# A change to a kernel

A Trainium2 kernel in raw Bass. Each change is traced through the code before it is run; then its result is given, and at the end why.

## The inputs

From the reference program:

~~~python
kernel_name = 'mk_decoder_postln_d4_seqx_r4_2c54ce'
~~~

The reference program's inputs, by name, type and shape:

~~~text
x: float32 [8, 256, 256]
ctx_1024: float32 [8, 120, 256]
fside_SxS2_0: float32 [256, 120]
mask_BxSxS2_ik1: int32 [8, 256, 120]
mask_BxS2_if0: int32 [8, 120]
L0_attn_Wq: float32 [256, 256]
L0_attn_bq: float32 [256]
L0_attn_Wk: float32 [256, 256]
L0_attn_bk: float32 [256]
L0_attn_Wv: float32 [256, 256]
L0_attn_bv: float32 [256]
L0_attn_Wo: float32 [256, 256]
L0_attn_bo: float32 [256]
L0_xattn_Wq: float32 [256, 256]
L0_xattn_bq: float32 [256]
L0_xattn_Wk: float32 [256, 256]
L0_xattn_bk: float32 [256]
L0_xattn_Wv: float32 [256, 256]
L0_xattn_bv: float32 [256]
L0_ffn_Wg: float32 [256, 8]
L0_ffn_W_in: float32 [8, 256, 1024]
L0_ffn_W_out: float32 [8, 512, 256]
L1_attn_w_lqkv: float32 [128, 384]
L1_attn_b_lqkv: float32 [384]
L1_attn_w_gqkv: float32 [128, 384]
L1_attn_b_gqkv: float32 [384]
L1_attn_w_comp: float32 [1024, 256]
L1_attn_b_comp: float32 [256]
L1_attn_w_lproj: float32 [128, 128]
L1_attn_b_lproj: float32 [128]
L1_attn_w_gproj: float32 [128, 128]
L1_attn_b_gproj: float32 [128]
L1_attn_w_gate: float32 [256, 2]
L1_attn_b_gate: float32 [2]
L1_xattn_WQ: float32 [16, 256, 16]
L1_xattn_WK: float32 [16, 256, 16]
L1_xattn_WV: float32 [16, 256, 16]
L1_xattn_WO: float32 [256, 256]
L1_ffn_weight: float32 [256, 256]
L1_ffn_bias: float32 [256]
L2_attn_proj_w: float32 [256, 768]
L2_attn_proj_b: float32 [768]
L2_attn_filter_time: float32 [2, 1, 512, 256]
L2_xattn_Wq: float32 [256, 256]
L2_xattn_bq: float32 [256]
L2_xattn_Wk: float32 [256, 256]
L2_xattn_bk: float32 [256]
L2_xattn_Wv: float32 [256, 256]
L2_xattn_bv: float32 [256]
L2_xattn_random_weights: float32 [256, 256]
L2_xattn_random_bias: float32 [256]
L2_ffn_router_W: float32 [256, 15]
L2_ffn_router_b: float32 [15]
L2_ffn_sW1: float32 [256, 256]
L2_ffn_sb1: float32 [256]
L2_ffn_sW2: float32 [256, 256]
L2_ffn_sb2: float32 [256]
L2_ffn_eW1: float32 [15, 256, 256]
L2_ffn_eb1: float32 [15, 256]
L2_ffn_eW2: float32 [15, 256, 256]
L2_ffn_eb2: float32 [15, 256]
L3_attn_Wq: float32 [256, 256]
L3_attn_bq: float32 [256]
L3_attn_Wk: float32 [256, 256]
L3_attn_bk: float32 [256]
L3_attn_Wv: float32 [256, 2048]
L3_attn_bv: float32 [2048]
L3_attn_gamma: float32 [256]
L3_attn_beta: float32 [256]
L3_xattn_Wq: float32 [256, 256]
L3_xattn_Wk: float32 [256, 256]
L3_xattn_Wv: float32 [256, 256]
L3_xattn_gq: float32 [16]
L3_xattn_bq: float32 [16]
L3_xattn_gk: float32 [16]
L3_xattn_bk: float32 [16]
L3_xattn_Wp: float32 [256, 256]
L3_xattn_bp: float32 [256]
L3_ffn_wqkv: float32 [2, 256, 1536]
L3_ffn_q_scale: float32 [2, 64]
L3_ffn_k_scale: float32 [2, 64]
L3_ffn_wo: float32 [2, 512, 256]
L3_ffn_ln_g: float32 [2, 256]
L3_ffn_ln_b: float32 [2, 256]
L3_ffn_w1: float32 [2, 256, 1364]
L3_ffn_b1: float32 [2, 1364]
L3_ffn_w2: float32 [2, 682, 256]
L3_ffn_b2: float32 [2, 256]
~~~

## The kernel

This version passes the check below. Parts that the changes do not touch are left out, as marked.

~~~python
from contextlib import ExitStack, contextmanager
import numpy as np
import concourse.bass as bass
from concourse import mybir
F32 = mybir.dt.float32
BF16 = mybir.dt.bfloat16
I32 = mybir.dt.int32
U32 = mybir.dt.uint32
ALU = mybir.AluOpType
ACT = mybir.ActivationFunctionType
AX = mybir.AxisListType
P = 128
B, L, D = 8, 256, 256
LC = 120
T = B * L
TILES = T // P
# ... lines 17 to 20 left out
KT = D // P
# ... lines 22 to 27 left out
    S = Names()
    S.x_copied = S.q_stored = sem("x_copied_or_q_stored")
    S.max_done = S.k_normed = sem("max_done_or_k_normed")
    S.probs_done = S.scalar_step = sem("probs_done_or_scalar_step")
    S.out_done = S.x_in_used = sem("out_done_or_x_in_used")
    S.out_stored = S.q_squared = sem("out_stored_or_q_squared")
    S.y_done = S.gate_stored = sem("y_done_or_gate_stored")
    S.residual_done = S.blank_done = sem("residual_done_or_blank_done")
    S.var_done = sem("var_done")
    S.rstd_done = sem("rstd_done")
    S.xT_done = sem("xT_done")
    S.vector_step = S.mu_done = sem("vector_step_or_mu_done")
    S.pool_step = sem("pool_step")
    S.aux_done = S.v_done = sem("aux_done_or_v_done")
    S.aux_stored = S.probsT_done = sem("aux_stored_or_probsT_done")
    S.hid_done = S.slots_loaded_0 = sem("hid_done_or_slots_loaded_0")
    S.hid_stored = S.slots_loaded_1 = sem("hid_stored_or_slots_loaded_1")
    S.x_normed = sem("x_normed")
    S.xT_stored = sem("xT_stored")
    S.stats_done = sem("stats_done")
    S.mean_done = sem("mean_done")
    S.y_added = S.gelu_done = sem("y_added_or_gelu_done")
    S.table_done = S.slots_loaded_2 = S.last_copied = sem("table_done_or_slots_loaded_2_or_last_copied")
    S.slot_done = S.k_stored = sem("slot_done_or_k_stored")
    S.hot_done = S.v_stored = sem("hot_done_or_v_stored")
    S.share_done = S.scores_done = sem("share_done_or_scores_done")
    S.shareT_done = S.oT_done = sem("shareT_done_or_oT_done")
    S.shareT_stored = S.oT_stored = sem("shareT_stored_or_oT_stored")
    S.row_turned = S.outT_stored = sem("row_turned_or_outT_stored")
    S.row_stored = S.out_turned = sem("row_stored_or_out_turned")
    S.inner_done = S.pair0_stored = sem("inner_done_or_pair0_stored")
    S.inner_stored = S.pair1_stored = sem("inner_stored_or_pair1_stored")
    S.back_summed = S.side_added = sem("back_summed_or_side_added")
    S.mid_stored = S.q_done = sem("mid_stored_or_q_done")
    S.mid_turned = S.k_done = sem("mid_turned_or_k_done")
    S.back_loaded_0 = S.sums_done = sem("back_loaded_0_or_sums_done")
    S.back_loaded_1 = S.k_squared = sem("back_loaded_1_or_k_squared")
    S.back_loaded_2 = S.q_summed = sem("back_loaded_2_or_q_summed")
    S.back_loaded_3 = S.k_summed = sem("back_loaded_3_or_k_summed")
    S.row_loaded_0 = S.rq_done = sem("row_loaded_0_or_rq_done")
    S.row_loaded_1 = S.rk_done = sem("row_loaded_1_or_rk_done")
    S.row_loaded_2 = S.q_rotated = sem("row_loaded_2_or_q_rotated")
    S.row_loaded_3 = S.gate_done = sem("row_loaded_3_or_gate_done")
    S.row_loaded_4 = S.xc_stored = sem("row_loaded_4_or_xc_stored")
    S.row_loaded_5 = S.sq_stored = sem("row_loaded_5_or_sq_stored")
    S.row_loaded_6 = S.spread_done = sem("row_loaded_6_or_spread_done")
    S.row_loaded_7 = S.root_done = sem("row_loaded_7_or_root_done")
    S.bias_loaded_0 = S.inverse_done = sem("bias_loaded_0_or_inverse_done")
    S.bias_loaded_1 = S.xc_scaled = sem("bias_loaded_1_or_xc_scaled")
    S.bias_loaded_2 = S.xn_stored = sem("bias_loaded_2_or_xn_stored")
    S.bias_loaded_3 = S.bias_added = sem("bias_loaded_3_or_bias_added")
    S.bias_loaded_4 = sem("bias_loaded_4")
    S.bias_loaded_5 = sem("bias_loaded_5")
    return S, [S.x_copied, S.bias_loaded_5], 52
def signals_of_odd_turns(sem):
    S = Names()
    S.qk_done = S.oT_stored = sem("odd_qk_done_or_oT_stored")
    S.q_stored = S.gk_done = sem("odd_q_stored_or_gk_done")
    S.k_stored = sem("odd_k_stored")
    S.v_done = sem("odd_v_done")
    S.v_stored = sem("odd_v_stored")
    S.scores_done = sem("odd_scores_done")
    S.max_done = S.gk_stored = sem("odd_max_done_or_gk_stored")
    S.probs_done = sem("odd_probs_done")
    S.probsT_done = sem("odd_probsT_done")
    S.probsT_stored = S.hid_done = sem("odd_probsT_stored_or_hid_done")
    S.out_done = sem("odd_out_done")
    S.y_done = sem("odd_y_done")
    S.residual_done = sem("odd_residual_done")
    S.var_done = S.k_normed = sem("odd_var_done_or_k_normed")
    S.rstd_done = S.q_squared = sem("odd_rstd_done_or_q_squared")
    S.xT_done = sem("odd_xT_done")
    S.vector_step = sem("odd_vector_step")
    S.scalar_step = S.back0_stored = sem("odd_scalar_step_or_back0_stored")
    S.pool_step = S.gv_done = sem("odd_pool_step_or_gv_done")
    S.aux_done = S.oT_done = sem("odd_aux_done_or_oT_done")
    S.aux_stored = S.gv_stored = sem("odd_aux_stored_or_gv_stored")
    S.hid_stored = S.back1_stored = sem("odd_hid_stored_or_back1_stored")
    S.x_normed = S.k_squared = sem("odd_x_normed_or_k_squared")
    S.side_added = sem("odd_side_added")
    S.xT_stored = sem("odd_xT_stored")
    S.q_done = S.cg_done = sem("odd_q_done_or_cg_done")
    S.k_done = S.cg_stored = sem("odd_k_done_or_cg_stored")
    S.q_rotated = S.pre_stats = sem("odd_q_rotated_or_pre_stats")
    S.q_turned = S.pre_mean = sem("odd_q_turned_or_pre_mean")
    S.stats_done = S.q_summed = sem("odd_stats_done_or_q_summed")
    S.mean_done = S.k_summed = sem("odd_mean_done_or_k_summed")
    S.y_added = S.rq_done = sem("odd_y_added_or_rq_done")
    S.sums_done = S.rk_done = sem("odd_sums_done_or_rk_done")
    S.spread_done = S.k_straight = sem("odd_spread_done_or_k_straight")
# ... lines 118 to 319 left out
def run_stages(nc, K, first, second, start):
    signals = K.S
    def program_of(a, b, engine):
        later = b(engine)
        for t, _ in enumerate(a(engine)):
# ... lines 325 to 377 left out
def mm(nc, out, pairs):
    for i, (lhsT, rhs) in enumerate(pairs):
        ins = nc.tensor.matmul(out, lhsT, rhs, start=(i == 0), stop=(i == len(pairs) - 1))
    return ins
def keep_busy(nc, K, bank, calls):
    for _ in range(calls):
        nc.tensor.matmul(bank[:, 0:P], K.ident[:], K.ident[:], start=True, stop=True)
# ... lines 385 to 566 left out
def softmax_scalar(nc, a, K, C, b, outT):
    S = K.S
    for u in range(C.units + LAG + 1 + 1):
        if u < C.units:
# ... lines 571 to 574 left out
            for n, (c, w, total) in enumerate(C.rows(u)):
# ... lines 576 to 585 left out
def softmax_vector(nc, v, K, C, b):
# ... lines 587 to 595 left out
    for u in range(C.units + LAG + 3 + 1):
        if u < C.units:
# ... lines 598 to 614 left out
            else:
                for n, (c, w, _) in enumerate(rows):
# ... lines 617 to 1167 left out
        yield
        for t in range(STEPS):
            if (b := at_step(t, 1, B)) is not None:
                store_qk(b)
            if (b := at_step(t - 1, 1, B)) is not None:
                c.exps(a, b)
            if (b := at_step(t - 4, 1, B)) is not None:
                c.store_x(a, b)
            yield
    def vector(v):
        def kept(b):
            nc.vector.tensor_scalar(keep[:, b % 2, :, :], mask[:, 2 * b:2 * b + 2, :], 0.0, None, ALU.not_equal
                                    ).then_inc(S.aux_stored, 1)
        def hide(b):
            v.wait_ge(S.scores_done, b + 1)
            v.wait_ge(S.aux_stored, b + 1)
            v.wait_ge(S.gate_done, b + 1)
            if b >= 2:
                v.wait_ge(S.probs_done, b - 1)
            nc.vector.tensor_tensor(hidden[:, b % 2, :, :],
                                    K.bank[c.SCORES][:, 0:2 * LC].rearrange("p (i k) -> p i k", i=2),
                                    keep[:, b % 2, :, :], ALU.mult).then_inc(S.side_added, 1)
            v.wait_ge(S.side_added, b + 1)
            nc.vector.tensor_tensor(hidden[:, b % 2, :, :], hidden[:, b % 2, :, :], gone[:, b % 2, :, :], ALU.add
                                    ).then_inc(S.hid_stored, 1)
            v.wait_ge(S.hid_stored, b + 1)
            c.maxima(v, b)
        weights_are_in(v, K, 1)
        v.wait_ge(K.mask_loaded, 16)
        yield
        for t in range(STEPS):
            if (b := at_step(t - 2, 1, B)) is not None:
                c.store_probs(v, b)
            if (b := at_step(t - 1, 1, B)) is not None:
                hide(b)
            if (b := at_step(t, 1, B)) is not None:
                if b >= 2:
                    v.wait_ge(S.hid_stored, b - 1)
                kept(b)
            if (b := at_step(t, 1, B)) is not None:
                c.store_values(v, b)
            if (b := at_step(t - 3, 1, B)) is not None:
                c.normalise(v, b)
            if (b := at_step(t - 2, 1, B)) is not None:
                c.residual(v, b)
            yield
    program = Names()
    program.sync, program.gpsimd, program.tensor, program.scalar, program.vector = sync, gpsimd, tensor, scalar, vector
    program.end = A.at
    return program
def linear_and_cross(nc, K):
    earlier = K.S
    first = linear_attention(nc, K)
    K.S_next = signals_after_linear(earlier)
    K.S = K.S_next
    second = cross_attention(nc, K, first, earlier)
    K.S = earlier
    run_stages(nc, K, first, second, 35)
def mixture_top2(nc, K):
    W, S, A = weights_of(K, 2), K.S, Arena(K)
    E, TOP, HT, RINGX, AHEAD = 8, 2, 4, 12, 12
    CAPACITY = -(-2 * T * 5 // (E * 4))
    EACH = CAPACITY // P
    assert CAPACITY == EACH * P
    ALL = TOP * TILES * E
    PARTS = [(e, first, n) for e in range(E) for first, n in ((0, 3), (3, EACH - 3))]
    GROUPED, RING = len(PARTS), 4
    WIDE, SLOTS, FAR = 3 * P, E * EACH, float(2 * TOP * T)
    padded = A(KT, 32)
    lT = A(GROUP)
    prob = A(TILES, E)
    best, where, wheref = A(TILES, 8), A(TILES, 8, dt=U32), A(TILES, 8)
    top, total = A(TILES), A(TILES)
    experts = A(E)
    hot, hot16 = A(TOP, TILES, E), A(TOP, TILES, E, dt=BF16)
    counts, run, keep = A(E, TOP, TILES), A(E, TOP, TILES), A(E, TOP, TILES)
    before16, ones16 = A(P, dt=BF16), A(P, dt=BF16)
    place, none, share = A(TOP, TILES), A(TOP, TILES), A(TOP, TILES)
    high, low, serial = A(TOP, TILES), A(TOP, TILES), A(TOP, TILES)
    numbers, lanes = A(SLOTS), A(P)
# ... lines 1248 to 1254 stand in the diff
    got = [K.weights[:, r * 2 * TOP * D:(r + 1) * 2 * TOP * D] for r in range(4)]
    assert PLACE[2] == 0 and 8 * TOP * D <= HIGH
    flat = "p e c i -> p (e c i)"
    tiles = [(q, i) for q in range(GROUPED) for i in range(PARTS[q][2])]
    tiles_before = [sum(n for _, _, n in PARTS[:q]) for q in range(GROUPED + 1)]
    STEPS = HT * (GROUPED + 2)
    back_loaded = [S.back_loaded_0, S.back_loaded_1, S.back_loaded_2, S.back_loaded_3]
    tokens_listed, backs_listed, low_done, entries_done = (S.slots_loaded_0, S.slots_loaded_1, S.slots_loaded_2,
                                                           S.bias_loaded_4)
    with turn(nc, K) as block:
        @block.sync
        def _(sp):
            follow_weights(sp, K, 2)
            for r in range(RING):
                sp.wait_ge(K.sent_top2[r], 16 * len(range(r, E * EACH, RING)))
            by_token = K.rows_back[0:TOP * T, :].rearrange("(b i p c) d -> b p i (c d)", b=B, i=2, p=P)
            for b in range(B):
                if b >= 4:
                    sp.wait_ge(S.back_summed, b - 3)
                sp.dma_start(got[b % 4].rearrange("p (i c) -> p i c", i=2), by_token[b]
                             ).then_inc(back_loaded[b % 4], 16)
        @block.gpsimd
        def _(p):
            nc.gpsimd.memset(padded, 0.0).then_inc(S.pool_step, 1)
            nc.gpsimd.iota(experts, pattern=[[1, E]], base=0, channel_multiplier=0,
                           allow_small_or_imprecise_dtypes=True)
            nc.gpsimd.memset(ones16, 1.0)
            nc.gpsimd.memset(before16, 1.0).then_inc(S.pool_step, 1)
            nc.gpsimd.memset(keep, 1.0).then_inc(S.pool_step, 1)
            p.wait_ge(S.pool_step, 3)
            nc.gpsimd.affine_select(out=before16, in_=before16, compare_op=ALU.is_gt, fill=0.0, base=0,
                                    pattern=[[1, P]], channel_multiplier=-1)
            nc.gpsimd.memset(keep[:, :, 0, 0:1], 0.0)
            nc.gpsimd.iota(numbers, pattern=[[1, SLOTS]], base=0, channel_multiplier=0,
                           allow_small_or_imprecise_dtypes=True)
            nc.gpsimd.iota(lanes, pattern=[[1, P]], base=0, channel_multiplier=0,
                           allow_small_or_imprecise_dtypes=True)
            for c in range(TOP):
                ins = nc.gpsimd.iota(serial[:, c, :], pattern=[[TOP * P, TILES]], base=c + 1, channel_multiplier=TOP,
                                     allow_small_or_imprecise_dtypes=True)
            ins.then_inc(S.pool_step, 1)
            def gather(j):
                if j >= RINGX:
                    p.wait_ge(S.row_stored, j - RINGX + 1)
                nc.gpsimd.indirect_dma_start(xt[:, j % RINGX, :], None, K.x_routed,
                                             bass.IndirectOffsetOnAxis(ap=token[:, j:j + 1], axis=0),
                                             bounds_check=T - 1, oob_is_err=False).then_inc(K.gathered[j // 2 % (RINGX // 2)], 16)
            p.wait_ge(K.x_routed_stored, 16 * B)
            p.wait_ge(K.back_cleared, 16)
            p.wait_ge(tokens_listed, 1)
            for j in range(AHEAD):
                gather(j)
            p.wait_ge(backs_listed, 1)
            for j in range(SLOTS):
                if j + AHEAD < SLOTS:
                    gather(j + AHEAD)
                r = j % RING
                p.wait_ge(S.out_stored, j + 1)
                nc.gpsimd.indirect_dma_start(K.rows_back, bass.IndirectOffsetOnAxis(ap=back[:, j:j + 1], axis=0), y[:, r, :],
                                             None, bounds_check=TOP * T - 1, oob_is_err=False).then_inc(K.sent_top2[r], 16)
            for b in range(B):
                batch_power(nc, p, K, tail, b)
        @block.tensor
        def _(pe):
            def turn_row(j):
                pe.wait_ge(K.gathered[j // 2 % (RINGX // 2)], 32 * (j // RINGX + 1))
                if j >= 2:
                    pe.wait_ge(S.row_stored, j - 1)
                for k in range(KT):
                    ins = nc.tensor.transpose(K.bank[6 + j % 2][:, k * P:(k + 1) * P], xt[:, j % RINGX, k * P:(k + 1) * P],
                                              K.ident[:])
                ins.then_inc(S.row_turned, 1)
            def hidden(q, m):
                e, _, n = PARTS[q]
                at = HT * q + m
                if m == 0:
                    pe.wait_ge(S.row_stored, tiles_before[q + 1])
                if at >= 2:
                    pe.wait_ge(S.inner_stored, at - 1)
                for part in range(2):
                    c = (part * HT + m) * P
                    ins = mm(nc, K.bank[2 * (at % 2) + part][:, 0:n * P],
                             [(W["w_in"][:, e * KT + k, c:c + P], xT[:, q % 2, k, 0:n * P]) for k in range(KT)])
                ins.then_inc(S.inner_done, 1)
            def outer(j):
                q, i = tiles[j]
                e = PARTS[q][0]
                pe.wait_ge(S.inner_stored, HT * (q + 1))
                if j >= 2:
                    pe.wait_ge(S.out_stored, j - 1)
                mm(nc, K.bank[4 + j % 2][:, 0:D],
                   [(hT[:, q % 2, m, i * P:(i + 1) * P], W["w_out"][:, e * HT + m, :]) for m in range(HT)]
                   ).then_inc(S.out_done, 1)
            def sum_back(b):
                pe.wait_ge(back_loaded[b % 4], 16 * (b // 4 + 1))
                if b >= 4:
                    pe.wait_ge(S.residual_done, b - 3)
                back = got[b % 4].rearrange("p (i c d) -> p i c d", i=2, c=TOP)
                for i in range(2):
                    ins = mm(nc, K.bank[b % 4][:, i * D:(i + 1) * D], [(K.ident[:], back[:, i, c, :]) for c in range(TOP)])
                ins.then_inc(S.back_summed, 1)
            pe.wait_ge(S.gate_stored, 1)
            for g in range(GROUPS):
                ins = mm(nc, K.bank[0][32 * g:32 * g + 32, :],
                         [(padded[:, k, :], K.x_feat[:, k, g * GROUP:(g + 1) * GROUP]) for k in range(KT)])
            ins.then_inc(S.aux_done, 1)
            pe.wait_ge(S.aux_stored, 1)
# ... lines 1362 to 1381 stand in the diff
                q, m = divmod(t, HT)
                if q < GROUPED:
                    hidden(q, m)
                if 1 <= q <= GROUPED and m < PARTS[q - 1][2]:
                    outer(tiles_before[q - 1] + m)
# ... lines 1387 to 1392 stand in the diff
                if b >= 3:
                    if b >= 5:
                        pe.wait_ge(S.xT_stored, b - 4)
                    batch_turn(nc, pe, K, b - 3, 6 + (b - 3) % 2)
        @block.scalar
        def _(a):
            def store_row(j):
                q, i = tiles[j]
                a.wait_ge(S.row_turned, j + 1)
                if i == 0 and q >= 2:
                    a.wait_ge(S.inner_done, HT * (q - 1))
                nc.scalar.copy(xT[:, q % 2, :, i * P:(i + 1) * P],
                               K.bank[6 + j % 2][:, 0:D].rearrange("p (k t) -> p k t", k=KT)).then_inc(S.row_stored, 1)
            def gelus(q, m):
                n, at = PARTS[q][2] * P, HT * q + m
                a.wait_ge(S.inner_done, at + 1)
                if at >= 2:
                    a.wait_ge(S.inner_stored, at - 1)
                nc.scalar.activation(gelu[:, at % 2, 0:n], K.bank[2 * (at % 2)][:, 0:n], ACT.Gelu).then_inc(S.gelu_done, 1)
            a.wait_ge(S.max_done, 1)
            nc.scalar.activation(prob, prob, ACT.Exp).then_inc(S.probs_done, 1)
            for j in range(PARTS[0][2]):
                store_row(j)
            for t in range(HT * GROUPED):
                q, m = divmod(t, HT)
                gelus(q, m)
                if q + 1 < GROUPED and 1 <= m <= PARTS[q + 1][2]:
                    store_row(tiles_before[q + 1] + m - 1)
            for b in range(B):
                batch_store(nc.scalar.copy, a, K, b, 6 + b % 2)
        @block.vector
        def _(v):
            then = Chain(v, S.vector_step)
            weights_are_in(v, K, 2)
            v.wait_ge(S.pool_step, 1)
            nc.vector.tensor_copy(padded[:, :, 0:E], W["wg"]).then_inc(S.gate_stored, 1)
            v.wait_ge(S.aux_done, 1)
            nc.vector.tensor_copy(lT, K.bank[0][:, :]).then_inc(S.aux_stored, 1)
            v.wait_ge(S.aux_done, 2)
            logits = K.bank[1][:, :].rearrange("p (j g e) -> p g j e", j=GT, g=GROUPS)[:, :, :, 0:E]
            by_group = lambda x: x.rearrange("p (g j) e -> p g j e", g=GROUPS)
            then(nc.vector.tensor_reduce(top.rearrange("p (g j) -> p g j", g=GROUPS), logits, AX.X, ALU.max))
            nc.vector.tensor_tensor(by_group(prob), logits,
                                    top.rearrange("p (g j) -> p g j", g=GROUPS).unsqueeze(3).broadcast_to(
                                        [P, GROUPS, GT, E]), ALU.subtract).then_inc(S.max_done, 1)
            v.wait_ge(S.probs_done, 1)
            then(nc.vector.tensor_reduce(total, prob, AX.X, ALU.add))
            then(nc.vector.reciprocal(total, total))
            then(nc.vector.tensor_tensor(prob, prob, spread(total, E), ALU.mult))
            for i in range(TILES):
                ins = nc.vector.max(best[:, i, :], prob[:, i, :])
            then(ins)
            for i in range(TILES):
                ins = nc.vector.max_index(where[:, i, :], best[:, i, :], prob[:, i, :])
            then(ins)
            then(nc.vector.tensor_copy(wheref, where))
            v.wait_ge(S.pool_step, 4)
            for c in range(TOP):
                ins = nc.vector.tensor_tensor(hot[:, c, :, :], experts.unsqueeze(1).broadcast_to([P, TILES, E]),
                                              wheref[:, :, c:c + 1].broadcast_to([P, TILES, E]), ALU.is_equal)
            then(ins)
            nc.vector.tensor_copy(hot16, hot).then_inc(S.hot_done, 1)
            v.wait_ge(S.aux_done, 3)
            by_tile = "p (c i e) -> p e c i"
            then(nc.vector.tensor_copy(counts, K.bank[3][:, 0:ALL].rearrange(by_tile, c=TOP, i=TILES)))
            then(nc.vector.tensor_tensor_scan(run.rearrange(flat), keep.rearrange(flat), counts.rearrange(flat),
                                              0.0, ALU.mult, ALU.add))
            then(nc.vector.tensor_tensor(run, run, counts, ALU.subtract))
            then(nc.vector.tensor_tensor(run, K.bank[2][:, 0:ALL].rearrange(by_tile, c=TOP, i=TILES), run, ALU.add))
            for c in range(TOP):
                ins = nc.vector.tensor_tensor(hot[:, c, :, :], hot[:, c, :, :],
                                              run[:, :, c, :].rearrange("p e i -> p i e"), ALU.mult)
            then(ins)
            then(nc.vector.tensor_reduce(place, hot, AX.X, ALU.add))
            by_rank = lambda x: x[:, :, 0:TOP].rearrange("p i c -> p c i")
            then(nc.vector.tensor_scalar(none, place, float(CAPACITY), None, ALU.is_lt))
            then(nc.vector.tensor_tensor(share, none, by_rank(best), ALU.mult))
            then(nc.vector.tensor_tensor(total, share[:, 0, :], share[:, 1, :], ALU.add))
            then(nc.vector.tensor_scalar(total, total, 1e-9, None, ALU.max))
            then(nc.vector.reciprocal(total, total))
            then(nc.vector.tensor_tensor(share, share, total.unsqueeze(1).broadcast_to([P, TOP, TILES]), ALU.mult))
            far = float(2 * E * CAPACITY)
            then(nc.vector.tensor_scalar(none, none, -far, far, ALU.mult, ALU.add))
            then(nc.vector.tensor_tensor(place, place, none, ALU.add))
            then(nc.vector.scalar_tensor_tensor(out=place, in0=by_rank(wheref), scalar=float(CAPACITY), in1=place,
                                                op0=ALU.mult, op1=ALU.add))
            then(nc.vector.tensor_scalar(high, place, 1.0 / P, 0.5 / P - 0.5, ALU.mult, ALU.add))
            then(nc.vector.tensor_scalar(high, high, ROUND, None, ALU.add))
            then(nc.vector.tensor_scalar(high, high, ROUND, None, ALU.subtract))
# ... lines 1482 to 1510 stand in the diff
                if m == 0 and q >= 2:
                    v.wait_ge(S.out_done, tiles_before[q - 1])
                nc.vector.tensor_tensor(hT[:, q % 2, m, 0:n], K.bank[2 * (at % 2) + 1][:, 0:n], gelu[:, at % 2, 0:n],
                                        ALU.mult).then_inc(S.inner_stored, 1)
            def store_out(j):
                v.wait_ge(S.out_done, j + 1)
                if j >= RING:
                    v.wait_ge(K.sent_top2[j % RING], 16 * (j // RING))
                nc.vector.tensor_scalar(y[:, j % RING, :], K.bank[4 + j % 2][:, 0:D], listed[:, 1, j:j + 1], None,
                                        ALU.mult).then_inc(S.out_stored, 1)
            def add_back(b):
                x2 = K.x_tok[:, 2 * b:2 * b + 2, :]
                v.wait_ge(S.back_summed, b + 1)
                nc.vector.tensor_tensor(x2, x2, K.bank[b % 4][:, :].rearrange("p (i d) -> p i d", i=2), ALU.add
                                        ).then_inc(S.residual_done, 1)
            for t in range(STEPS):
                q, m = divmod(t, HT)
                if q < GROUPED:
                    store_inner(q, m)
                if 1 <= q <= GROUPED and m < PARTS[q - 1][2]:
                    store_out(tiles_before[q - 1] + m)
            for b in range(B + 1):
                if b < B:
                    add_back(b)
                    batch_statistics(nc, v, K, tail, b)
                if b:
                    batch_normalise(nc, v, K, tail, b - 1)
def causal_masks(nc, p, K, masks):
    for m, _ in masks:
        nc.gpsimd.memset(m, 0.0).then_inc(K.S.pool_step, 1)
    p.wait_ge(K.S.pool_step, len(masks))
    for m, kind in masks:
        sign = -1 if kind == "recent" else 1
        ins = nc.gpsimd.affine_select(out=m, in_=m, compare_op=ALU.is_ge, fill=MASKED, base=0,
                                      pattern=[[-sign, P]], channel_multiplier=sign)
        ins.then_inc(K.S.pool_step, 1)
    p.wait_ge(K.S.pool_step, 2 * len(masks))
    for m, kind in masks:
        if kind == "paired":
            nc.gpsimd.affine_select(out=m[:, 0:P // 2], in_=m[:, 0:P // 2], compare_op=ALU.is_gt, fill=MASKED,
                                    base=P // 2, pattern=[[0, P // 2]], channel_multiplier=-1)
def local_global_attention(nc, K):
    W, S, A = weights_of(K, 3), K.S, Arena(K)
    H, HD = 8, 16
    SPAN, LEAD = 12, 4
    UNITS, QUADS, EVENTS = GROUPS * SPAN, GROUPS * SPAN // 2, GROUPS * 3
    STEPS = (GROUPS - 1) * SPAN + 29
    SM, TB, X, YA, YV, YX = (0, 1), (2, 3), 4, 5, 6, 7
    qT, kz = A(2, L), A(2, 2, L)
    gq, gkz, cg = A(P), A(2, P), A(P)
    vh, gvh = A(2, 2, H, 32), A(H, 32)
    probs, probsT = A(3, 2, 3 * P), A(2, 2, 3 * P)
    low, outT, o, den = A(2, 2, 2), A(2, L), A(2, 2, P), A(2, 2, 4)
    oT, ogT = A(2, L), A(P, 4)
    both, junk = A(2, 2, D), A(D)
    logit, top, gate, total = A(GT, 2), A(GT), A(GT, 2), A(GT)
    hide, parity, qk_bias = A(4 * P), A(2), A(6)
    tail = tail_buffers2(A)
    def batch_of_unit(u):
        g, r = divmod(u, SPAN)
        return 2 * g + r // 4 if r < 8 else None
    def blocks(u):
        if batch_of_unit(u) is None:
            return ((0, 0, P, 3 * P),)
        return ((0, 0, P, 0), (1, P, 2 * P, P))
    def heads(u):
        m = u % 4
        return [4 * (m // 2) + m % 2 + 2 * s for s in range(2)]
    def units_through(b):
        return SPAN * (b // 2) + 4 * (b % 2) + 4
    def locals_in(e):
        return e - e // 3
    with turn(nc, K) as block:
        @block.sync
        def _(sp):
            follow_weights(sp, K, 3)
            fill = K.rows_in.rearrange("(n p) c -> p n c", p=P)
            for k in range(KT):
                sp.dma_start(fill[:, :, k * P:(k + 1) * P], K.ident[:].unsqueeze(1).broadcast_to([P, 62, P])
                             ).then_inc(K.rows_cleared, 16)
# ... lines 1591 to 1611 left out
        def _(pe):
# ... lines 1613 to 1649 left out
            def scores(u):
# ... lines 1651 to 1659 left out
                for i, at, width, _ in blocks(u):
                    for s, h in enumerate(heads(u)):
# ... lines 1662 to 1680 left out
            def products(u):
# ... lines 1682 to 1690 left out
                for i in range(1 if b is None else 2):
                    for s, h in enumerate(heads(u)):
# ... lines 1693 to 1741 left out
            for t in range(STEPS):
                keep_busy(nc, K, K.bank[X], {0: 4, 4: 5}.get(t, 0))
# ... lines 1744 to 1995 left out
def side_attention(nc, K):
    W, S, A = weights_of(K, 4), K.S, Arena(K)
    H, HD = 16, 16
    QUADS, LEAD, RING = 4, 4, 4
# ... lines 2000 to 2012 left out
    with turn(nc, K) as block:
# ... lines 2014 to 2034 left out
        def _(pe):
# ... lines 2036 to 2086 left out
            for t in range(STEPS):
                keep_busy(nc, K, K.bank[Z], {0: 4, 1: 3, 2: 4}.get(t, 0))
# ... lines 2089 to 2115 left out
        def _(a):
# ... lines 2117 to 2126 left out
            def store_probs(u):
                if u >= 2:
                    a.wait_ge(S.out_done, u - 1)
                for r, stored in enumerate((S.pair0_stored, S.pair1_stored)):
# ... lines 2131 to 2611 left out
def random_feature_attention(nc, K, first, earlier, ahead):
# ... lines 2613 to 2635 left out
    def tensor(pe):
        weights_are_in(pe, K, 7)
        pe.wait_ge(earlier.q_stored, 3 * B)
        for n, w in enumerate((W["wq"], W["wk"])):
# ... lines 2640 to 2784 left out
def mixture_top3(nc, K):
    W, S, A = weights_of(K, 8), K.S, Arena(K)
    E, TOP, ROW = 15, 3, 258
    ALL = TOP * TILES * E
    TILED = (TOP * T - E) // P + E
    RING, ROWS, SETS, REGS = 4, 8, 6, 8
# ... lines 2791 to 2796 left out
    xt, xT, hT, y = A(ROWS, ROW), A(2, KT, P), A(2, KT, P), A(RING, D)
    hid = A(2, GROUP)
    mid = hid[:, 0, :].rearrange("p (n d) -> p n d", n=2)
    lT = xT.rearrange("p n k t -> p (n k t)")
    tail = tail_buffers2(A)
    prob, share, seen = A(TILES, E), A(TILES, 16), A(TILES, E)
# ... lines 2803 to 2824 left out
    with turn(nc, K) as block:
        @block.sync
        def _(sp):
# ... lines 2828 to 2832 left out
            def load_rows(j):
                if j >= ROWS:
                    sp.wait_ge(K.sent[(j - ROWS) % RING], 16 * ((j - ROWS) // RING + 1))
                sp.dma_start(xt[:, j % ROWS, :], K.rows_in[j * P:(j + 1) * P, :]).then_inc(row_loaded[j % ROWS], 16)
# ... lines 2837 to 2867 left out
        def _(p):
# ... lines 2869 to 2876 left out
            nc.gpsimd.memset(share[:, :, E:E + 1], 1.0)
# ... lines 2878 to 2899 left out
            for j in range(TILED):
                r = j % RING
                p.wait_ge(S.out_stored, j + 1)
                to = xt[:, j % ROWS, D + 1:D + 2].bitcast(U32)
# ... lines 2904 to 2908 left out
        def _(pe):
# ... lines 2910 to 2930 left out
            for n, (at, w) in enumerate(((0, half), (half, ALL - half))):
# ... lines 2932 to 2935 left out
            for n in range(GROUPS):
                if n:
                    pe.wait_ge(S.shareT_stored, n)
                for i in range(GT):
                    ins = nc.tensor.transpose(K.bank[0][0:16, i * P:(i + 1) * P], share[:, n * GT + i, :], K.ident[:])
# ... lines 2941 to 2959 left out
            def turn_row(j):
# ... lines 2961 to 2963 left out
                for k in range(KT):
                    ins = nc.tensor.transpose(K.bank[j % 2][:, k * P:(k + 1) * P], xt[:, j % ROWS, k * P:(k + 1) * P],
                                              K.ident[:])
                ins.then_inc(S.row_turned, 1)
            def inner(j, e):
# ... lines 2969 to 2971 left out
                mm(nc, K.bank[2 + j % 2][:, 0:D],
                   [(xT[:, j % 2, k, :], W["w1"][:, bass.ds(2 * e + k, 1), :].rearrange("p o c -> p (o c)"))
# ... lines 2974 to 2982 left out
            def outer(j, e):
# ... lines 2984 to 2986 left out
                mm(nc, K.bank[4 + j % 2][:, 0:D],
                   [(hT[:, j % 2, m, :], W["w2"][:, bass.ds(2 * e + m, 1), :].rearrange("p o c -> p (o c)"))
# ... lines 2989 to 2993 left out
            keep_busy(nc, K, K.bank[0], 10)
            owners = [pe.alloc_register(f"owner{n}") for n in range(2 * REGS)]
            of = {}
            for t in range(TILED + 3):
                if t < TILED:
                    turn_row(t)
                if t % REGS == 1 and t <= TILED:
# ... lines 3001 to 3003 left out
                    for i in range(n):
                        of[t - 1 + i] = pe.snap(owners[at + i], min_val=0, max_val=E - 1)
                if 1 <= t <= TILED:
                    inner(t - 1, of[t - 1])
                if 2 <= t <= TILED + 1:
                    turn_mid(t - 2)
                if 3 <= t:
                    outer(t - 3, of[t - 3])
# ... lines 3012 to 3028 left out
        def _(a):
# ... lines 3030 to 3047 left out
            def rectify(j):
# ... lines 3049 to 3052 left out
                for m in range(2):
                    ins = nc.scalar.activation(hT[:, j % 2, m, :], K.bank[6 + j % 2][:, m * P:(m + 1) * P], ACT.Relu,
# ... lines 3055 to 3064 left out
        def _(v):
# ... lines 3066 to 3096 left out
            nc.vector.tensor_tensor(share[:, :, 0:E], seen, prob, ALU.mult).then_inc(S.share_done, 1)
# ... lines 3098 to 3141 left out
            def store_row(j):
# ... lines 3143 to 3145 left out
                nc.vector.tensor_copy(xT[:, j % 2, :, :].rearrange("p k t -> p (k t)"), K.bank[j % 2][:, 0:D]
                                      ).then_inc(S.row_stored, 1)
            def store_out(j):
# ... lines 3149 to 3151 left out
                nc.vector.tensor_scalar(y[:, j % RING, :], K.bank[4 + j % 2][:, 0:D], xt[:, j % ROWS, D:D + 1], None,
# ... lines 3153 to 3170 left out
def grouped_attention(nc, K):
# ... lines 3172 to 3192 left out
    turn_at = {use: n for n, use in enumerate(uses)}
    def heads(u):
        return [2 * (u % PAIRS) + s for s in range(2)]
    with turn(nc, K) as block:
# ... lines 3197 to 3219 left out
        def _(pe):
# ... lines 3221 to 3253 left out
            def scores(u):
# ... lines 3255 to 3260 left out
                for i in range(2):
                    for s, h in enumerate(heads(u)):
# ... lines 3263 to 3277 left out
            def products(u):
# ... lines 3279 to 3285 left out
                for k in range(2):
                    for s, h in enumerate(heads(u)):
# ... lines 3288 to 3298 left out
            for n, w in enumerate((W["gamma"], W["beta"])):
# ... lines 3300 to 3303 left out
            for t in range(STEPS):
                keep_busy(nc, K, K.bank[0], {2: 10, 3: 5, 4: 6, 5: 4, BACK + 26: 16, BACK + 30: 20}.get(t, 0))
# ... lines 3306 to 3324 left out
        def _(a):
# ... lines 3326 to 3345 left out
            def exps(u):
# ... lines 3347 to 3352 left out
                for s, h in enumerate(heads(u)):
# ... lines 3354 to 3483 left out
def sigmoid_attention(nc, K):
# ... lines 3485 to 3500 left out
    for t in range(STEPS):
        for at, kind in enumerate(("q", "kv", "q turned", "k turned")):
            if (b := at_step(t - at - 4 * (at // 2), QUADS, B)) is not None:
                uses.append((kind, b))
    turn_at = {use: n for n, use in enumerate(uses)}
    def by_head(x):
        return x.rearrange("p i (h d) -> p (i h) d", h=H)
    with turn(nc, K) as block:
# ... lines 3509 to 3529 left out
        def _(pe):
# ... lines 3531 to 3542 left out
            def project_kv(b):
# ... lines 3544 to 3546 left out
                for n, w in enumerate((wk, W["wv"])):
# ... lines 3548 to 3600 left out
            for t in range(STEPS):
                keep_busy(nc, K, K.bank[Z if t < LEAD + 1 else 0],
# ... lines 3603 to 3666 left out
        def _(v):
# ... lines 3668 to 3736 left out
            for n, w in enumerate((W["gq"], W["bq"])):
# ... lines 3738 to 3779 left out
def local_attention(nc, K, W, layer):
# ... lines 3781 to 3810 left out
    with turn(nc, K) as block:
# ... lines 3812 to 3841 left out
        def _(pe):
# ... lines 3843 to 3924 left out
            for t in range(STEPS):
                keep_busy(nc, K, K.bank[X], {0: 7, 2: 8, 3: 3}.get(t, 0))
# ... lines 3927 to 4020 left out
        def _(v):
# ... lines 4022 to 4026 left out
            for n, s in ((0, W["qs"]), (2, W["ks"])):
                scale = s[:, layer:layer + 1, :]
                nc.vector.tensor_tensor(rot[:, :, n, :], tables[:, :, n, :], scale.broadcast_to([P, 2, HD]), ALU.mult)
                for to, of in ((0, 32), (32, 0)):
                    ins = nc.vector.tensor_tensor(rot[:, :, n + 1, to:to + 32], tables[:, :, n + 1, to:to + 32],
                                                  scale[:, :, of:of + 32].broadcast_to([P, 2, 32]), ALU.mult)
# ... lines 4033 to 4132 left out
def local_ffn(nc, K, W, layer, last):
    S, A = K.S, Arena(K)
    HT, LEAD, RING = 6, 6, 4
# ... lines 4136 to 4150 left out
    with turn(nc, K) as block:
# ... lines 4152 to 4183 left out
        def _(pe):
# ... lines 4185 to 4233 left out
            for t in range(STEPS):
                if (b := at_step(t, HT, B)) is not None:
                    mean(b)
                keep_busy(nc, K, K.bank[Y], {0: 4, 2: 6, LEAD: 15}.get(t, 0))
# ... lines 4238 to 4554 left out
~~~

## The check

Each version is built for the chip and then run in the instruction-level simulator with its race detector on. The run must end, and the outputs must be finite and agree with the reference within bounds. A version can fail by a data race, a semaphore race, a deadlock, NaN or inf, wrong values, a read of memory that it has not written, or a refusal by the build. The simulator fills memory that was never written with NaN and refuses most reads of bytes that still belong to an earlier tile.

## Change 1, to the kernel above

~~~diff
--- before.py
+++ after.py
@@ -1248,10 +1248,12 @@
     listed, token, back, gates = A(2, SLOTS), A(SLOTS, dt=U32), A(SLOTS, dt=U32), A(SLOTS)
     tail = tail_buffers2(A)
     at = A.at
-    in_high, entries, in_low = A(TOP, TILES, SLOTS), A(TOP, TILES, 2, SLOTS), A(TOP, TILES, P)
+    in_high, entries, in_low = A(TOP, TILES, SLOTS), A(2, TOP, TILES, SLOTS), A(TOP, TILES, P)
     A.at = at
-    xt, xT, hT = A(RINGX, D), A(2, KT, WIDE), A(2, HT, WIDE)
+    xT, hT = A(2, KT, WIDE), A(2, HT, WIDE)
     gelu, y = A(2, WIDE), A(RING, D)
+    A.at = max(A.at, at + TOP * TILES * (3 * SLOTS + P))
+    xt = A(RINGX, D)
     got = [K.weights[:, r * 2 * TOP * D:(r + 1) * 2 * TOP * D] for r in range(4)]
     assert PLACE[2] == 0 and 8 * TOP * D <= HIGH
     flat = "p e c i -> p (e c i)"
@@ -1362,20 +1364,22 @@
             for j in range(GT):
                 ins = nc.tensor.transpose(K.bank[1][:, j * P:(j + 1) * P], lT[:, j * P:(j + 1) * P], K.ident[:])
             ins.then_inc(S.aux_done, 1)
+            keep_busy(nc, K, K.bank[0], 11)
             pe.wait_ge(S.hot_done, 1)
             pe.wait_ge(S.pool_step, 4)
             hot_all = hot16.rearrange("p c i e -> p (c i e)")
             mm(nc, K.bank[3][:, 0:ALL], [(ones16, hot_all)])
             mm(nc, K.bank[2][:, 0:ALL], [(before16, hot_all)]).then_inc(S.aux_done, 1)
-            pe.wait_ge(entries_done, 1)
-            for c in range(TOP):
-                for i in range(TILES):
-                    pe.wait_ge(low_done, 4 * c + i // 4 + 1)
-                    ins = nc.tensor.matmul(K.bank[5][:, 0:2 * SLOTS], in_low[:, c, i, :],
-                                           entries[:, c, i, :, :].rearrange("p n s -> p (n s)"),
-                                           start=c == 0 and i == 0, stop=c == TOP - 1 and i == TILES - 1)
-            ins.then_inc(S.aux_done, 1)
-            keep_busy(nc, K, K.bank[0], 12)
+            keep_busy(nc, K, K.bank[0], 20)
+            for n in range(2):
+                pe.wait_ge(entries_done, n + 1)
+                for c in range(TOP):
+                    for i in range(TILES):
+                        if n == 0:
+                            pe.wait_ge(low_done, 4 * c + i // 4 + 1)
+                        ins = nc.tensor.matmul(K.bank[4 + n][:, 0:SLOTS], in_low[:, c, i, :], entries[:, n, c, i, :],
+                                               start=c == 0 and i == 0, stop=c == TOP - 1 and i == TILES - 1)
+                ins.then_inc(S.aux_done, 1)
             for j in range(PARTS[0][2]):
                 turn_row(j)
             for t in range(STEPS):
@@ -1387,6 +1391,7 @@
                 if q + 1 < GROUPED and 1 <= m <= PARTS[q + 1][2]:
                     turn_row(tiles_before[q + 1] + m - 1)
             pe.wait_ge(S.out_stored, len(tiles))
+            keep_busy(nc, K, K.bank[0], 22)
             for b in range(B + 3):
                 if b < B:
                     sum_back(b)
@@ -1482,29 +1487,30 @@
             then(nc.vector.scalar_tensor_tensor(out=low, in0=high, scalar=-float(P), in1=place, op0=ALU.mult, op1=ALU.add))
             wide = [P, TOP * TILES, SLOTS]
             of = lambda x: x.rearrange("p c i -> p (c i)").unsqueeze(2)
-            each = entries.rearrange("p c i n s -> p (c i) n s")
+            each = lambda n: entries[:, n, :, :, :].rearrange("p c i s -> p (c i) s")
+            all_high = in_high.rearrange("p c i s -> p (c i) s")
             then(nc.vector.tensor_tensor(in_high.rearrange("p c i s -> p (c i) s"), numbers.unsqueeze(1).broadcast_to(wide),
                                          of(high).broadcast_to(wide), ALU.is_equal))
-            for n, value in enumerate((serial, share)):
-                ins = nc.vector.tensor_tensor(each[:, :, n, :], in_high.rearrange("p c i s -> p (c i) s"),
-                                              of(value).broadcast_to(wide), ALU.mult)
-            ins.then_inc(entries_done, 1)
+            nc.vector.tensor_tensor(each(0), all_high, of(serial).broadcast_to(wide), ALU.mult).then_inc(entries_done, 1)
             for c in range(TOP):
                 for i in range(0, TILES, 4):
                     nc.vector.tensor_tensor(in_low[:, c, i:i + 4, :], lanes.unsqueeze(1).broadcast_to([P, 4, P]),
                                             low[:, c, i:i + 4].unsqueeze(2).broadcast_to([P, 4, P]), ALU.is_equal
                                             ).then_inc(low_done, 1)
             v.wait_ge(S.aux_done, 4)
-            then(nc.vector.tensor_copy(listed.rearrange("p n s -> p (n s)"), K.bank[5][:, 0:2 * SLOTS]))
+            then(nc.vector.tensor_copy(listed[:, 0, :], K.bank[4][:, 0:SLOTS]))
             entry, number = listed[:, 0, :], gates
             then(nc.vector.tensor_scalar(number, entry, 0.5, -0.75, ALU.mult, ALU.add))
             then(nc.vector.tensor_scalar(number, number, ROUND, None, ALU.add))
             then(nc.vector.tensor_scalar(number, number, ROUND, 0.0, ALU.subtract, ALU.max))
             nc.vector.tensor_copy(token, number).then_inc(tokens_listed, 1)
+            nc.vector.tensor_tensor(each(1), all_high, of(share).broadcast_to(wide), ALU.mult).then_inc(entries_done, 1)
             v.wait_ge(tokens_listed, 1)
             then(nc.vector.tensor_scalar(number, entry, 0.5, FAR, ALU.is_lt, ALU.mult))
             then(nc.vector.scalar_tensor_tensor(out=number, in0=entry, scalar=-1.0, in1=number, op0=ALU.add, op1=ALU.add))
             nc.vector.tensor_copy(back, number).then_inc(backs_listed, 1)
+            v.wait_ge(S.aux_done, 5)
+            then(nc.vector.tensor_copy(listed[:, 1, :], K.bank[5][:, 0:SLOTS]))
             def store_inner(q, m):
                 n, at = PARTS[q][2] * P, HT * q + m
                 v.wait_ge(S.gelu_done, at + 1)
~~~

### Trace

1. Hunks in order.
   - Buffers: `entries` goes from `(TOP, TILES, 2, SLOTS)` to `(2, TOP, TILES, SLOTS)`, and `xt` is placed past the scratch after `A.at = max(...)`.
   - Tensor, first part: `keep_busy` of 11 and 20 calls on bank 0 is added and the 12-call one removed. The listing matmuls split into two groups on banks 4 and 5, with `entries_done` waits 1 and 2 and `aux_done` reaching 5.
   - Tensor, later: `keep_busy` of 22 calls on bank 0 after the `out_stored` wait.
   - Vector: `each` becomes a function of n, each(1) moves after `tokens_listed`, and `listed` is copied in two halves from banks 4 and 5.

2. Layout numbers. CAPACITY = ceil(2·2048·5/32) = 640, so EACH = 5 and SLOTS = 40. Counting floats from `at`: `in_high` 0–1280, `entries` 1280–3840, `in_low` 3840–7936. The new expression gives 2·16·(3·40+128) = 7936, exactly the scratch end. Over the scratch lie `xT` 0–1536, `hT` 1536–4608, `gelu` 4608–5376 and `y` 5376–6400. `xt` takes 7936–11008, clear of all three scratch tiles. The earlier layout ended at 9472, so growth is 1536 floats, 6 KiB per partition. The start `at` depends on `tail_buffers2` and the Arena limit, which are left out, so no total can be formed.

3. Can a gather land on live scratch? The Pool queue runs `gather(0)` to `gather(11)` after `tokens_listed` reaches 1. That now precedes each(1), which reads `in_high` and writes `entries`, and it precedes the second matmul group, which reads `in_low`. The gathers write only `xt`, at 7936 and beyond. No byte is shared, so the early start is covered by the move.

4. Can `store_row(0)` on the Scalar queue overwrite `in_high` or `entries` too soon? It writes `xT` 0–1536 after `row_turned` 1. That increment is on the transposes of `turn_row(0)`, issued behind the second listing group; the Trainium skill states that matmuls start and complete in program order. That group began after `entries_done` 2, which each(1) carries at its completion, so each(1)'s read of `in_high` is finished as well. Every link is a semaphore or the PE order.

5. The other overlays. `hT` and `y` are written by the Vector queue, which first does `v.wait_ge(S.aux_done, 5)`: PE reads of `entries` and `in_low` are over. `gelu` at 4608–5376 overlies `in_low`; `gelus(0, 0)` waits `inner_done` 1, attached to matmuls behind the listing groups. Closed by those two waits.

6. `aux_done` by count: the gate matmuls 1, the transposes 2, `before16` 3, group n=0 4, group n=1 5. Vector waits 1, 2, 3, 4, 5 at the matching reads. All increments are from PE in order. `entries_done`: each(0) gives 1, each(1) gives 2, both from Vector, and the second comes only after `aux_done` 4, which follows PE's first wait. `low_done` still reaches 8; the n=0 loop waits 4·c + i//4 + 1, first 1, at c=0, i=8 it is 3, last 8. For n=1 no wait is needed because PE has already seen 8.

7. Is there a cycle? PE waits `entries_done` 2, Vector gives it after `aux_done` 4, PE gives that after `entries_done` 1 and `low_done` 8, and Vector issues those before its wait on 4. Pool needs only `tokens_listed` and `backs_listed`; the latter comes before Vector's wait on 5. The chain is acyclic.

8. PSUM of the listing. The n=0 group has `start` at c=0, i=0 and fills bank 4 columns 0–39; n=1 does the same in bank 5. Separate banks mean neither clears the other's bits. While PE writes bank 5, Vector reads bank 4, so there is no collision. `outer(0)` writes bank 4 and `outer(1)` bank 5, neither waiting on `out_stored`. Both wait `inner_stored` at 4, and Vector issues `store_inner` behind both copies, each wrapped in `then`. Chain's body is left out; its use with `S.vector_step` throughout marks it as increment and wait. Even without that wait, an increment on a later instruction follows the copies in the strict FIFO queue.

9. Bank 0 under the early `keep_busy` calls. The 11 calls come after PE's `aux_stored` 1, which sits on the `lT` copy, bank 0's only reader so far. The 20 calls touch bank 0 while Vector may read banks 1, 2 and 3. Scalar's `Exp` works in SBUF. `hidden(0, 0)` later overwrites bank 0 with `start`, on the same engine. No reader meets these calls.

10. Could the 22 late calls strike a bank 0 still being read by Scalar? The last even `at` is 62 of 64, read by the 63rd `gelus`. Vector's `store_inner` waits `gelu_done` 63 before its increment, and the last `outer` waited `inner_stored` 64. PE holds that ordering. `sum_back(0)` then writes bank 0 on PE after the dummies, starting its own groups. Vector first reads it at `back_summed` 1.

11. Vector data. `all_high` is written inside `then` before each(0). `number` is `gates`; after the `token` copy, each(1) does not touch it, and `v.wait_ge(tokens_listed, 1)` still stands before `number` is rewritten. `share` is not rewritten in the printed lines between its normalisation and each(1). `listed[:, 1, :]` is written before `store_out(0)` uses it as a scalar, and `listed[:, 0, :]` is written before `entry` is read. No gap in definition appears.

12. Shapes. `entries[:, n, :, :, :]` merges c and i, since their strides are 640 and 40: `[P, 32, 40]`, equal to `wide`. The matmul rhs `entries[:, n, c, i, :]` is `[P, 40]`, contiguous; lhsT is `[P, 128]`; the output is 40 fp32 columns. Every Vector instruction has at most one PSUM input. The values equal the earlier `2 * SLOTS` product cut into halves.

13. Weighing. The riskiest new access is the gather into `xt` while each(1) and the second group still use the scratch; it is closed by `A.at = max(A.at, at + TOP * TILES * (3 * SLOTS + P))`. The reuse of `xT` is closed by `entries_done` 2 and PE order. What stays open is only 6 KiB of growth against an unprinted limit. The forecast is a pass.

Verdict before the run: it passes the check (chance of passing: 88 in 100).

### Result

The version passed the check. It also gave the right result on a Trainium2 chip.

## Why change 1 passed

A near version failed with a data race:

~~~text
RaceCondition: Single-core race (core 0)
WRITE(work) without proper synchronization with prior op READ(work) which is DVE instruction #442, but this WRITE is only synchronized with DVE instructions through #441. The current op is SDMA packets on SWDGE queue 0 (qPoolDynamic) engines 0,1,2,3,4,5,6,7,8,9,10,11,12,13,14,15 (#0 on engine 0).
Prior Instruction I-4641 : DVE TensorTensor out=[dt.float32@work_set+5568:[[14544, 128], [1, 1280]]] in=[dt.float32@work_set+3008:[[14544, 128], [1, 1280]], dt.float32@work_set+2472:[[14544, 128], [1, 32], [0, 40]]] op=AluOpType.mult  update:S[bias_loaded_4]++1
[cut]
~~~

From that version to this one:

~~~diff
--- before.py
+++ after.py
@@ -1251,6 +1251,8 @@
     in_high, entries, in_low = A(TOP, TILES, SLOTS), A(2, TOP, TILES, SLOTS), A(TOP, TILES, P)
     A.at = at
-    xt, xT, hT = A(RINGX, D), A(2, KT, WIDE), A(2, HT, WIDE)
+    xT, hT = A(2, KT, WIDE), A(2, HT, WIDE)
     gelu, y = A(2, WIDE), A(RING, D)
+    A.at = max(A.at, at + TOP * TILES * (3 * SLOTS + P))
+    xt = A(RINGX, D)
     got = [K.weights[:, r * 2 * TOP * D:(r + 1) * 2 * TOP * D] for r in range(4)]
     assert PLACE[2] == 0 and 8 * TOP * D <= HIGH
~~~

The riskiest place is `xt`. The change moves `each(1)`, which reads `in_high` and writes the second half of `entries`, behind `nc.vector.tensor_copy(token, number).then_inc(tokens_listed, 1)`. The Pool queue starts its gathers after `p.wait_ge(tokens_listed, 1)`, so nothing orders the first twelve behind `each(1)`, or behind the second matmul group, which still reads `entries` and `in_low`.

The near version kept `xt` first over the scratch. Its message names the read: `work_set+3008`, 1280 floats, is `in_high`; the output at 5568 = 3008 + 1280 + 1280 is `entries[1]`; the update of `bias_loaded_4` is `entries_done`. The SWDGE write is synchronized only through DVE #441, while this read is #442. With `xt` at 3008, its 12 × 256 = 3072 floats end at 6080, over `in_high` and part of `entries`.

Here `A.at = max(A.at, at + TOP * TILES * (3 * SLOTS + P))` puts `xt` at 3008 + 7936 = 10944, ending at 14016, with no scratch byte shared. In the kernel before the change `xt` lay over the scratch safely, because both products and the whole listing group preceded `tokens_listed`, through `aux_done` 4.

The deciding rule, from the message, is that a DMA write must be synchronized with every earlier read of its bytes by a compute instruction. The code supplies disjoint bytes instead.

The trace in hindsight. Step 3 decided it: gathers write only from 7936 past `at`, clear of `each(1)` and the second group.

Step 8 is false in "While PE writes bank 5, Vector reads bank 4": group n=1 waits for `entries_done` 2, from an instruction behind the bank 4 copy, so that copy is over. Step 9 is false in "while Vector may read banks 1, 2 and 3": during the 20 calls bank 1's reads are already over, since `hot_done` follows them. Step 7 is too narrow in "Pool needs only `tokens_listed` and `backs_listed`": Pool also waits for `x_routed_stored`, `back_cleared`, `row_stored` and `out_stored`, but nothing up to `aux_done` 5 needs what Pool does behind those waits, so the chain stays acyclic. None of these changes the verdict.

Step 8 leaned on Chain's left-out body, with a FIFO fallback. The space doubt of step 2 is settled by the pass; the near message's row of 14544 floats is also above 14016.

To carry over. When work is moved behind the increment that releases another queue, check every buffer that queue then writes against the bytes the moved instruction, and those waiting on it, still use. Where nothing orders that queue's writes behind the moved work any longer, overlaid scratch that was safe under the old order needs a new order, such as a later wait, or separate bytes.
